# A change to a kernel

A Trainium2 kernel in raw Bass. Each change is traced through the code before it is run; then its result is given, and at the end why.

## The kernel

This version passes the check below. Parts that the changes do not touch are left out, as marked.

~~~python
from contextlib import ExitStack
import numpy as np
import concourse.bass as bass
from concourse import mybir
F32 = mybir.dt.float32
F32R = mybir.dt.float32r
ALU = mybir.AluOpType
ACT = mybir.ActivationFunctionType
AX = mybir.AxisListType.X
P = 128
STREAMS = 4
LN_EPS = 1e-5
# ... lines 13 to 19 left out
def f32(ap):
    return ap.bitcast(F32)
def decoder_layer(nc, x, ctx, ctx_t, norm_w, norm_b, qkv_wt, qk_b, v_b, proj_wt, proj_b, w_cq, b_cq, w_c, b_c,
                  w_q, b_q, wl_t, b_l, gate_t, corr, wg, wu, wd, wg_s, wu_s, wd_s, ident_in, tri8_in,
                  tri4_in, diag_in, out):
    B, L, D = x.shape
    S = ctx.shape[1]
    KB = D // P
    I = wg.shape[2]
    G = STREAMS
    NGRP = B // G
    SB = 125
    NSB = S // SB
    SP_ = S + S % 2
    TOK = G * L
    PAIRS = G // 2
    ATT_SCALE = float(1.0 / np.sqrt(L))
# ... lines 37 to 47 left out
    with outer:
        bank = [outer.enter_context(nc.psum_tensor(f"bank{n}", [P, 512], F32)) for n in range(8)]
# ... lines 50 to 52 left out
        with ExitStack() as c1:
            def sb(name, shape, dt=F32):
                return c1.enter_context(nc.sbuf_tensor(name, shape, dt))
            def sem(name):
                return c1.enter_context(nc.semaphore(name))
            v_bank = bank[4:6]
            z_bank = bank[4:6]
# ... lines 60 to 73 stand in the diff
            pb_wide, bl_wide, wc_wide = sb("pb_wide", [L, D]), sb("bl_wide", [L, D]), sb("wc_wide", [L, D])
            wcq, wq = sb("wcq", [P, KB]), sb("wq", [P, KB])
            b3, b_sum = sb("b3", [L, 3]), sb("b_sum", [L, 1])
            diag = sb("diag", [L, G, G])
# ... lines 78 to 83 left out
            h_hi, h_lo = sb("h_hi", [P, KB, TOK], F32R), sb("h_lo", [P, KB, TOK], F32R)
            v_hi, v_lo = sb("v_hi", [P, KB, TOK], F32R), sb("v_lo", [P, KB, TOK], F32R)
            op_hi = [sb(f"op_hi{j}", [P, 512], F32R) for j in range(G)]
            op_lo = [sb(f"op_lo{j}", [P, 512], F32R) for j in range(G)]
            tmp = [tmp_all[:, j, :] for j in range(G)]
            smx, ssum, sinv = sb("smx", [P, G, 2]), sb("ssum", [P, G, 2]), sb("sinv", [P, G, 2])
            x1 = sb("x1", [L, G, D])
            st2, mv2, r2a, r2 = sb("st2", [L, G, 6]), sb("mv2", [L, G, 2]), sb("r2a", [L, G]), sb("r2", [L, G])
# ... lines 92 to 97 stand in the diff
            ctxtf = sb("ctxtf", [P, G, KB, S])
            ctx_hi, ctx_lo = sb("ctx_hi", [SB, G, NSB, D], F32R), sb("ctx_lo", [SB, G, NSB, D], F32R)
            ctxt_hi, ctxt_lo = sb("ctxt_hi", [P, G, KB, SP_], F32R), sb("ctxt_lo", [P, G, KB, SP_], F32R)
            smx2, ssum2, sinv2 = sb("smx2", [L, G]), sb("ssum2", [L, G]), sb("sinv2", [L, G])
# ... lines 102 to 104 left out
            b4 = sb("b4", [L, G])
            bm = sb("bm", [L, G, G])
# ... lines 107 to 116 stand in the diff
            t_h, h_hi_ok, h_lo_ok = sem("h_transposed"), sem("h_hi_ready"), sem("h_lo_ready")
            qk_mm, qk_f_ok, qk_hi_ok, qk_lo_ok = sem("qk_product"), sem("qk_biased"), sem("qk_hi_ready"), sem("qk_lo_ready")
            v_mm, v_hi_ok, v_lo_ok = sem("v_product"), sem("v_hi_ready"), sem("v_lo_ready")
            sc_mm, smx_ok, exp_ok, sinv_ok = sem("scores_product"), sem("scores_max"), sem("scores_exp"), sem("scores_inv_sum")
            w_hi_ok, w_lo_ok = sem("probs_hi_ready"), sem("probs_lo_ready")
            g_mm, g_hi_ok, g_lo_ok = sem("probs_proj_product"), sem("probs_proj_hi"), sem("probs_proj_lo")
            ao_mm, x1_ok, st2_ok, mv2_ok = sem("attention_out"), sem("x1_ready"), sem("ln2_stats"), sem("ln2_moments")
            r2a_ok, r2_ok, c_ok, x1b_ok = sem("ln2_var_eps"), sem("ln2_rstd"), sem("c_ready"), sem("x1_biased")
            rdot_ok = sem("row_term_ready")
            t_c, ct_ok, c_hi_ok, c_lo_ok = sem("c_transposed"), sem("ct_ready"), sem("c_hi_ready"), sem("c_lo_ready")
            ctw_ok, cw_hi_ok, cw_lo_ok = sem("c_weighted"), sem("cw_hi_ready"), sem("cw_lo_ready")
            cx_hi_ok, cx_lo_ok = sem("context_hi_ready"), sem("context_lo_ready")
            s_mm, smx2_ok, exp2_ok, sinv2_ok = sem("similarity"), sem("sim_max"), sem("sim_exp"), sem("sim_inv_sum")
# ... lines 130 to 132 left out
            t_x, x_hi_ok, x_lo_ok = sem("x23_transposed"), sem("x23_hi_ready"), sem("x23_lo_ready")
            t_m, mneg_ok, mexp_ok, minv_ok, mrow_ok = sem("m_transposed"), sem("m_max"), sem("m_exp"), sem("m_inv_sum"), sem("b_att_rows")
# ... lines 135 to 142 stand in the diff
            block = c1.enter_context(nc.Block())
            @block.sync
            def _(sp):
                sp.dma_start(xt[:, :, :], x_tiles[:, 0:G, :]).then_inc(x_in, 16)
                sp.dma_start(ident[:, :], ident_in).then_inc(w_in, 16)
                sp.dma_start(nw[:, :], norm_w).then_inc(w_in, 16)
                sp.dma_start(nb[:, :], norm_b).then_inc(w_in, 16)
# ... lines 150 to 168 stand in the diff
                        sp.wait_ge(hh_ok, G * (i + 1))
                        sp.wait_ge(res0_ok, G * (i + 1))
                        sp.wait_ge(w_in, 16)
                        sp.dma_start(xt[:, :, :], x_tiles[:, bass.ds(batch + G, G), :]).then_inc(x_in, 16)
                        for j in range(G):
                            sp.wait_ge(cx_lo_ok, G * i + j + 1)
                            sp.wait_ge(w_in, 16)
                            load_context(batch + G, j)
# ... lines 177 to 185 stand in the diff
                group(NGRP - 1, True)
                sp.wait_ge(x2_st, 16 * (NGRP + 1))
            @block.tensor
            def _(pe):
                pe.wait_ge(wide, 1)
                for k in range(KB):
                    pe.matmul(m_bank[0:L, :], nb_wide[:, k, :], wqkv_f[:, k, 0:2 * D], start=(k == 0), stop=(k == KB - 1))
                for half in range(KB):
                    for k in range(KB):
# ... lines 195 to 202 stand in the diff
                        for k in range(KB):
                            t = pe.transpose(bank[j][:, k * L:(k + 1) * L], hh[:, j, k * P:(k + 1) * P], ident[0:L, 0:L])
# ... lines 205 to 207 left out
                def group(i, last_group):
                    ev = [G * i + j + 1 for j in range(G)]
                    for j in range(G):
                        pe.wait_ge(h_lo_ok, ev[j])
                        for k in range(KB):
                            t = slice(j * L, (j + 1) * L)
# ... lines 214 to 223 left out
                    def v_product(half):
                        n = slice(2 * D + half * P, 2 * D + (half + 1) * P)
                        for k in range(KB):
                            last = mm3(pe, v_bank[half][:, 0:TOK], wqkv_hi[:, k, n], wqkv_lo[:, k, n], h_hi[:, k, :], h_lo[:, k, :],
                                       k == 0, k == KB - 1)
                        last.then_inc(v_mm, 1)
                    scores(0)
                    pe.wait_ge(x2_ok, PAIRS * (i + 1))
                    v_product(0)
                    scores(1)
# ... lines 234 to 240 stand in the diff
                                n = slice(q * D + half * P, q * D + (half + 1) * P)
# ... lines 242 to 249 stand in the diff
                            n = slice(k * D, (k + 1) * D)
# ... lines 251 to 269 stand in the diff
                        for k in range(KB):
# ... lines 271 to 278 stand in the diff
                            last = pe.transpose(bank[j][0:SB, b * L:(b + 1) * L], tmp[j][0:L, b * SB:(b + 1) * SB], ident[0:L, 0:L])
                        last.then_inc(t_a, 1)
                    pe.wait_ge(m4_ok, G * (i + 1))
                    pe.transpose(m_bank[0:G, 0:L], m4[:, :], ident[0:L, 0:L]).then_inc(t_m, 1)
                    for j in range(G):
                        pe.wait_ge(a_lo_ok, ev[j])
                        for b in range(NSB):
                            t = slice(b * L, (b + 1) * L)
                            last = mm3(pe, bank[j][0:L, 0:D], op_hi[j][0:SB, t], op_lo[j][0:SB, t], ctx_hi[:, j, b, :],
                                       ctx_lo[:, j, b, :], b == 0, b == NSB - 1)
                        last.then_inc(c2q_mm, 1)
                    for j in range(2):
# ... lines 291 to 296 left out
                        if j == 0:
                            pe.transpose(m_bank[0:L, P:P + G], mrow[:, :], ident[0:G, 0:G]).then_inc(t_b, 1)
# ... lines 299 to 307 left out
                    for j in range(G):
# ... lines 309 to 311 left out
                        for k in range(2 * KB):
# ... lines 313 to 315 left out
                            if j == 0 and k == 0:
                                for h in range(KB):
                                    last = pe.transpose(m_bank[:, h * G:(h + 1) * G], q2c_row[:, h * P:(h + 1) * P], ident[0:G, 0:G])
# ... lines 319 to 322 left out
                    for j in range(G):
                        for k in range(KB):
                            last = mm3(pe, z_of(j), x4_hi[:, j, k, :], x4_lo[:, j, k, :], wl_hi[:, 3 * KB + k, :],
                                       wl_lo[:, 3 * KB + k, :], False, k == KB - 1, skip_group_check=True)
# ... lines 327 to 332 stand in the diff
            @block.scalar
            def _(act):
                def residual(g):
                    act.wait_ge(x_in, 16 * (g + 1))
# ... lines 337 to 339 left out
                    for j in range(G):
                        act.activation(res[:, j, :], xt[:, j, :], ACT.Identity, bias=ln1[:, 9, j:j + 1],
                                       scale=ln1[:, 7, j:j + 1]).then_inc(res0_ok, 1)
                def context_hi(i, j):
                    act.wait_ge(cx_in[j], 32 * (i + 1))
                    act.activation(ctxt_hi[:, j, :, 0:S], ctxtf[:, j, :, :], ACT.Copy)
                    act.activation(ctx_hi[:, j, :, :], ctxf[0:SB, j, :, :], ACT.Copy).then_inc(cx_hi_ok, 1)
                def h_high(g):
                    for j in range(G):
                        act.wait_ge(t_h, G * g + j + 1)
                        act.activation(h_hi[:, :, j * L:(j + 1) * L], bank[j][:, 0:KB * L].rearrange("p (k t) -> p k t", k=KB),
                                       ACT.Copy).then_inc(h_hi_ok, 1)
                def group(i, last):
                    ev = [G * i + j + 1 for j in range(G)]
                    def qk_high(j):
                        act.wait_ge(qk_f_ok, ev[j])
                        act.activation(op_hi[j][0:L, :], tmp[j][0:L, :], ACT.Copy).then_inc(qk_hi_ok, 1)
                    def exps(j):
# ... lines 358 to 364 stand in the diff
                        act.wait_ge(sinv_ok, ev[j])
                        for half in range(KB):
# ... lines 367 to 372 stand in the diff
                    qk_high(2)
                    qk_high(3)
                    exps(0)
                    probs_high(0)
                    exps(1)
# ... lines 378 to 400 stand in the diff
                                       accum_out=ssum2[:, j:j + 1]).then_inc(exp2_ok, 1)
                    for j in range(G):
                        act.wait_ge(t_a, ev[j])
                        act.activation(op_hi[j][0:SB, 0:NSB * L], bank[j][0:SB, 0:NSB * L], ACT.Copy).then_inc(a_hi_ok, 1)
                    act.wait_ge(mneg_ok, i + 1)
                    act.activation(mexp[:, :], m_bank[0:G, 0:L], ACT.Exp, bias=mneg[:, :], accum_out=msum[:, :]).then_inc(mexp_ok, 1)
                    for j in range(G):
                        act.wait_ge(c2q_mm, ev[j])
                        act.wait_ge(sinv2_ok, ev[j])
                        act.activation(tmp[j][0:L, 0:D], bank[j][0:L, 0:D], ACT.Copy, scale=sinv2[:, j:j + 1]).then_inc(c2q_ok, 1)
                    for j in range(G):
                        act.wait_ge(t_x, ev[j])
                        act.activation(op_hi[j][:, 0:2 * KB * L], bank[j][:, 0:2 * KB * L], ACT.Copy).then_inc(x_hi_ok, 1)
# ... lines 414 to 416 left out
                    act.activation(x4_hi[:, :, :, :], x4[:, :, :, :], ACT.Copy).then_inc(x4_hi_ok, 1)
                    if not last:
                        h_high(i + 1)
                        context_hi(i + 1, 1)
# ... lines 421 to 428 stand in the diff
                    group(i, False)
                group(NGRP - 1, True)
            @block.gpsimd
            def _(pool):
# ... lines 433 to 455 left out
                def residual_bias(g):
                    for j in range(G):
                        pool.wait_ge(res0_ok, G * g + j + 1)
                        pool.tensor_tensor(res[:, j, :], res[:, j, :], pb_wide[:, :], ALU.add).then_inc(res_ok, 1)
                def context_lo(i, j):
                    pool.wait_ge(cx_hi_ok, G * i + j + 1)
                    pool.tensor_tensor(ctxt_lo[:, j, :, 0:S], ctxtf[:, j, :, :], f32(ctxt_hi[:, j, :, 0:S]), ALU.subtract)
                    pool.tensor_tensor(ctx_lo[:, j, :, :], ctxf[0:SB, j, :, :], f32(ctx_hi[:, j, :, :]), ALU.subtract).then_inc(cx_lo_ok, 1)
                def group(i, last):
                    ev = [G * i + j + 1 for j in range(G)]
                    for j in range(G):
                        pool.wait_ge(qk_hi_ok, ev[j])
                        pool.tensor_tensor(op_lo[j][0:L, :], tmp[j][0:L, :], f32(op_hi[j][0:L, :]), ALU.subtract).then_inc(qk_lo_ok, 1)
# ... lines 469 to 485 stand in the diff
                    if not last:
# ... lines 487 to 495 stand in the diff
                    group(i, False)
                group(NGRP - 1, True)
            @block.vector
            def _(dve):
                def ln1_moments(g):
                    dve.wait_ge(x_in, 16 * (g + 1))
# ... lines 502 to 509 left out
                def normalise_h(g):
# ... lines 511 to 513 left out
                    for j in range(G):
                        dve.tensor_scalar(hh[:, j, :], xt[:, j, :], mv1[:, j, 0:1], ln1[:, 6, j:j + 1], ALU.subtract,
                                          ALU.mult).then_inc(hh_ok, 1)
                def h_low(g):
                    for j in range(G):
                        dve.wait_ge(h_hi_ok, G * g + j + 1)
                        t = slice(j * L, (j + 1) * L)
                        dve.tensor_tensor(h_lo[:, :, t], bank[j][:, 0:KB * L].rearrange("p (k t) -> p k t", k=KB),
                                          f32(h_hi[:, :, t]), ALU.subtract).then_inc(h_lo_ok, 1)
                def group(i, last):
# ... lines 524 to 532 stand in the diff
                    def probs_low(j):
                        dve.wait_ge(w_hi_ok, ev[j])
                        for half in range(KB):
                            n = slice(half * D, (half + 1) * D)
                            w = dve.scalar_tensor_tensor(op_lo[j][:, n], tmp[j][:, n], sinv[:, j, half:half + 1], f32(op_hi[j][:, n]),
                                                         ALU.mult, ALU.subtract)
                        w.then_inc(w_lo_ok, 1)
                    def x1_sum(j):
                        dve.wait_ge(ao_mm, ev[j])
                        dve.tensor_tensor(x1[:, j, :], bank[j][0:L, 0:D], res[:, j, :], ALU.add).then_inc(x1_ok, 1)
                    def x1_stats(j):
                        dve.wait_ge(x1_ok, ev[j])
                        dve.bn_stats(st2[:, j, :], x1[:, j, :]).then_inc(st2_ok, 1)
                    def x1_moments(j):
                        dve.wait_ge(st2_ok, ev[j])
                        dve.tensor_copy(held[0:L, 1 + j:2 + j], mhalf[:, 0:1])
                        dve.bn_aggr(mv2[:, j, :], st2[:, j, :]).then_inc(mv2_ok, 1)
                    def c_rows(j):
# ... lines 551 to 556 stand in the diff
                    score_max(0)
                    inv_sum(0)
# ... lines 559 to 561 left out
                    inv_sum(1)
                    score_max(3)
# ... lines 564 to 614 stand in the diff
                        dve.reciprocal(sinv2[:, j:j + 1], ssum2[:, j:j + 1]).then_inc(sinv2_ok, 1)
                    for j in range(G):
                        if j == 1:
                            dve.wait_ge(t_m, i + 1)
                            dve.reduce_max(mneg[:, :], m_bank[0:G, 0:L], AX, negate=True).then_inc(mneg_ok, 1)
                        dve.wait_ge(a_hi_ok, ev[j])
                        dve.tensor_tensor(op_lo[j][0:SB, 0:NSB * L], bank[j][0:SB, 0:NSB * L], f32(op_hi[j][0:SB, 0:NSB * L]),
                                          ALU.subtract).then_inc(a_lo_ok, 1)
# ... lines 623 to 625 left out
                    dve.tensor_scalar(mrow[:, :], mexp[:, :], minv[:, 0:1], None, ALU.mult).then_inc(mrow_ok, 1)
                    for j in range(G):
                        dve.wait_ge(c2q_ok, ev[j])
                        dve.tensor_tensor(tmp[j][0:L, D:2 * D], tmp[j][0:L, 0:D], c[:, j, :], ALU.mult).then_inc(x3_ok, 1)
                        if j == 0 and not last:
                            ln1_moments(i + 1)
                        if j == 1:
                            dve.wait_ge(t_b, i + 1)
                            dve.tensor_copy(b4[:, :], m_bank[0:L, P:P + G]).then_inc(b4_ok, 1)
                            dve.wait_ge(b4_ok, i + 1)
                            dve.tensor_tensor(bm[:, :, :], diag[:, :, :], b4[:, :].unsqueeze(2).to_broadcast([L, G, G]),
                                              ALU.mult).then_inc(bm_ok, 1)
                    for j in range(G):
                        dve.wait_ge(x_hi_ok, ev[j])
                        dve.tensor_tensor(op_lo[j][:, 0:2 * KB * L], bank[j][:, 0:2 * KB * L], f32(op_hi[j][:, 0:2 * KB * L]),
                                          ALU.subtract).then_inc(x_lo_ok, 1)
                        if j == 1:
                            dve.wait_ge(q2c_mm, i + 1)
                            dve.tensor_copy(q2c_row[:, :], m_bank[0:G, D:2 * D]).then_inc(q2cr_ok, 1)
                    dve.wait_ge(t_q, i + 1)
                    dve.tensor_copy(q2c[:, :, :], m_bank[:, 0:KB * G].rearrange("p (k g) -> p k g", k=KB)).then_inc(q2c_ok, 1)
# ... lines 647 to 653 left out
                    dve.tensor_tensor(x4_lo[:, :, :, :], x4[:, :, :, :], f32(x4_hi[:, :, :, :]), ALU.subtract).then_inc(x4_lo_ok, 1)
# ... lines 655 to 657 left out
                    for q in range(PAIRS):
                        dve.wait_ge(z_mm, PAIRS * i + q + 1)
                        dve.tensor_tensor(x1[:, 2 * q:2 * q + 2, :], z_bank[q][0:L, :].rearrange("p (g d) -> p g d", g=2),
                                          x1[:, 2 * q:2 * q + 2, :], ALU.add).then_inc(x2_ok, 1)
# ... lines 662 to 668 left out
                dve.wait_ge(x2_ok, PAIRS)
                dve.memset(f32(ctxt_hi[:, :, :, S:SP_]), 0.0).then_inc(consts, 1)
# ... lines 671 to 696 stand in the diff
        with ExitStack() as c2:
            def sb(name, shape, dt=F32):
                return c2.enter_context(nc.sbuf_tensor(name, shape, dt))
            def sem(name):
                return c2.enter_context(nc.semaphore(name))
            T = FFN_TILES
            g_bank, u_bank, y_bank, h_bank = bank[0:2], bank[2:4], bank[4:6], bank[6:8]
# ... lines 704 to 750 left out
            def _(sp):
# ... lines 752 to 755 left out
                def spread_cw(g, p):
# ... lines 757 to 759 left out
                    sp.dma_start(cw_wide[p][:, :, :], cw_dram[p].partition_broadcast(P)).then_inc(cw_in, 16)
# ... lines 761 to 765 left out
                sp.dma_start(corr_w[:, :], corr.partition_broadcast(P)).then_inc(wk_in, 16)
                sp.dma_start(tri8[:, :, :], tri8_in.partition_broadcast(P)).then_inc(wk_in, 16)
                sp.dma_start(tri4[:, :, :], tri4_in.partition_broadcast(P)).then_inc(wk_in, 16)
                sp.dma_start(gate_f[:, :, :], gate_t.rearrange("(k p) n -> p k n", p=P)).then_inc(wk_in, 16)
                for e in ORDER:
                    for half, (w, ws) in enumerate(((wg, wg_s), (wu, wu_s))):
                        src = ws if e == NEXP else w[e]
                        sp.dma_start(wgu_f[:, e, half, :, :], src.rearrange("(k p) n -> p k n", p=P)).then_inc(wx_in[e], 16)
# ... lines 774 to 877 left out
            def _(act):
                def h3_high(g, p):
                    for k in range(KB):
                        act.wait_ge(t_h3, KB * g + k + 1)
                        act.activation(h3_hi[p][:, k, :], h_bank[k][:, :], ACT.Copy).then_inc(h3_hi_ok, 1)
                def copy_logits(g):
                    act.wait_ge(lg_mm, g + 1)
                    act.activation(lgt[:, :], h_bank[0][0:2 * NEXP, :], ACT.Copy).then_inc(lgt_ok, 1)
                def exp_logits(g):
                    act.wait_ge(lg_ok, g + 1)
                    act.activation(den[:, :, :], lg[:, :, :], ACT.Exp, scale=-1.0).then_inc(eneg_ok, 1)
                def copy_cw(g):
# ... lines 890 to 892 left out
                    act.activation(cwt[:, :], h_bank[0][0:NEXP, :], ACT.Copy).then_inc(cwt_ok, 1)
                def split_high(n):
# ... lines 895 to 897 left out
                    act.activation(wd_hi[:, e, :], wd_f[:, e, :], ACT.Copy).then_inc(w_hi_ok, 1)
# ... lines 899 to 902 left out
                def act_high(g, p, n):
                    act.wait_ge(af_ok, NE * g + n + 1)
                    act.activation(a_hi[n % (AHEAD + 1)][:, :], af[(p + n) % 2][:, :], ACT.Copy).then_inc(a_hi_ok, 1)
# ... lines 906 to 937 left out
            def _(pool):
                def rstd(g):
# ... lines 940 to 942 left out
                    pool.tensor_tensor(r3a[:, :], mv3[:, :, 1], eps2[:, :], ALU.add).then_inc(r3a_ok, 1)
                    pool.wait_ge(r3a_ok, g + 1)
                    pool.tensor_tensor(r3[:, :], r3a[:, :], mhalf2[:, :], ALU.pow).then_inc(r3_ok, 1)
                def expert(g, p, n):
# ... lines 947 to 950 left out
                    pool.tensor_tensor(sg[b][:, :], sg[b][:, :], cw_wide[p][:, ORDER[n], :], ALU.mult).then_inc(sgw_ok, 1)
# ... lines 952 to 963 left out
            def _(dve):
# ... lines 965 to 974 left out
                def normalise(g):
# ... lines 976 to 979 left out
                    for t in range(T):
                        dve.tensor_scalar(h3[:, t, :], x2n[:, t, :], mv3[:, t, 0:1], r3[:, t:t + 1], ALU.subtract,
                                          ALU.mult).then_inc(h3_ok, 1)
                def h3_low(g, p):
                    for k in range(KB):
                        dve.wait_ge(h3_hi_ok, KB * g + k + 1)
                        dve.tensor_tensor(h3_lo[p][:, k, :], h_bank[k][:, :], f32(h3_hi[p][:, k, :]), ALU.subtract).then_inc(h3_lo_ok, 1)
                def sum_logits(g):
# ... lines 988 to 990 left out
                    dve.tensor_tensor(lg[:, :, :], lg2[:, :, 0:NEXP], lg2[:, :, NEXP:2 * NEXP], ALU.add).then_inc(lg_ok, 1)
# ... lines 992 to 1034 left out
                def product(g, p, n):
# ... lines 1036 to 1041 left out
                    dve.tensor_tensor(af[b][:, :], u_bank[b][:, :], sg[b][:, :], ALU.mult).then_inc(af_ok, 1)
                def act_low(g, p, n):
                    b = n % (AHEAD + 1)
                    dve.wait_ge(a_hi_ok, NE * g + n + 1)
                    dve.tensor_tensor(a_lo[b][:, :], af[(p + n) % 2][:, :], f32(a_hi[b][:, :]), ALU.subtract).then_inc(a_lo_ok, 1)
                def finish(g, p, nth):
                    dve.wait_ge(y_mm, g + 1)
                    dve.wait_ge(x2_in[p], 16 * nth)
                    for q in range(2):
                        x2q = x2t[p][:, 2 * q:2 * q + 2, :]
                        dve.tensor_tensor(x2q, y_bank[q][:, :].rearrange("p (t d) -> p t d", t=2), x2q, ALU.add).then_inc(out_ok, 1)
# ... lines 1053 to 1100 left out
def kernel(**inputs):
# ... lines 1102 to 1104 left out
    D = a["x"].shape[2]
# ... lines 1106 to 1127 left out
~~~

## The check

Each version is built for the chip and then run in the instruction-level simulator with its race detector on. The run must end, and the outputs must be finite and agree with the reference within bounds. A version can fail by a data race, a semaphore race, a deadlock, NaN or inf, wrong values, a read of memory that it has not written, or a refusal by the build. The simulator fills memory that was never written with NaN and refuses most reads of bytes that still belong to an earlier tile.

## Change 1, to the kernel above

~~~diff
--- before.py
+++ after.py
@@ -60,14 +60,13 @@
             m_bank = bank[6]
             ctxf = sb("ctxf", [P, G, NSB, D])
             tmp_all = sb("tmp", [P, G, 512])
-            staging = ctxf[:, :, :, :].rearrange("p g b d -> p (g b d)")
-            wqkv_f = staging[:, 0:3 * KB * D].rearrange("p (k n) -> p k n", k=KB)
-            wp_f = staging[:, 3 * KB * D:4 * KB * D].rearrange("p (k n) -> p k n", k=KB)
+            assert 2 * NSB == 3 * KB
+            wqkv_f = ctxf[:, 2:4, :, :].rearrange("p g b d -> p (g b d)").rearrange("p (k n) -> p k n", k=KB)
             wl_f = tmp_all[:, :, :].rearrange("p g (k n) -> p (g k) n", n=D)
             wqkv_hi, wqkv_lo = sb("wqkv_hi", [P, KB, 3 * D], F32R), sb("wqkv_lo", [P, KB, 3 * D], F32R)
             wp_hi, wp_lo = sb("wp_hi", [P, KB, D], F32R), sb("wp_lo", [P, KB, D], F32R)
             wl_hi, wl_lo = sb("wl_hi", [P, 4 * KB, D], F32R), sb("wl_lo", [P, 4 * KB, D], F32R)
-            nw, nb = sb("nw", [P, KB]), sb("nb", [P, KB])
+            nw, nb, nwq = sb("nw", [P, KB]), sb("nb", [P, KB]), sb("nwq", [P, KB])
             nb_wide = sb("nb_wide", [P, KB, L])
             qk_bias, qk_bias0 = sb("qk_bias", [L, 2 * D]), sb("qk_bias0", [L, 2 * D])
             v_bias, v_bias0 = sb("v_bias", [P, KB]), sb("v_bias0", [P, KB])
@@ -92,6 +91,7 @@
             c = sb("c", [L, G, D])
             cwc, rdot = sb("cwc", [L, D]), sb("rdot", [L, G])
             ct = sb("ct", [P, G, KB, L])
+            wp_f = ct[:, :, :, :].rearrange("p g k t -> p (g k t)")[:, 0:KB * D].rearrange("p (k n) -> p k n", k=KB)
             c_hi, c_lo = sb("c_hi", [P, G, KB, L], F32R), sb("c_lo", [P, G, KB, L], F32R)
             ctw = sb("ctw", [P, G, KB, L])
             cw_hi, cw_lo = sb("cw_hi", [P, G, KB, L], F32R), sb("cw_lo", [P, G, KB, L], F32R)
@@ -107,10 +107,12 @@
             q2c_row, q2c = sb("q2c_row", [G, D]), sb("q2c", [P, KB, G])
             x4 = ctw
             x4_hi, x4_lo = cw_hi, cw_lo
-            w_in, x_in = sem("weights_in"), sem("x_in")
+            w_in, wpl_in, late_in, x_in = sem("qkv_weights_in"), sem("proj_and_l_weights_in"), sem("constants_in"), sem("x_in")
             cx_in = [sem(f"context{j}_in") for j in range(G)]
             wide = sem("nb_widened")
-            w_split, bias_mm, bias_ok = sem("weights_split"), sem("bias_product"), sem("bias_ready")
+            nwq_ok, qk_bias_ok = sem("q_norm_scale"), sem("qk_bias_sum")
+            w_split, w2_hi_ok, w2_split = sem("qkv_weights_split"), sem("other_weights_hi"), sem("other_weights_split")
+            bias_mm, bias_ok = sem("bias_product"), sem("bias_ready")
             consts = sem("constants_set")
             st1_ok, mv1_ok, ln1_step = sem("ln1_stats"), sem("ln1_moments"), sem("ln1_scalars")
             hh_ok, res0_ok, res_ok = sem("hh_ready"), sem("residual_scaled"), sem("residual_ready")
@@ -135,8 +137,9 @@
             t_b, b4_ok, bm_ok, q2c_mm, q2cr_ok = sem("b_att_transposed"), sem("b_att_columns"), sem("b_att_masked"), sem("q2c_product"), sem("q2c_rows")
             t_q, q2c_ok, x4_ok, x4_hi_ok, x4_lo_ok = sem("q2c_transposed"), sem("q2c_ready"), sem("x4_ready"), sem("x4_hi_ready"), sem("x4_lo_ready")
             z_mm, x2_ok = sem("z_product"), sem("x2_ready")
-            smx_raw, b_sum_ok = sem("scores_max_raw"), sem("b_sum_ready")
-            NSETUP = 17
+            b_sum_ok = sem("b_sum_ready")
+            QKV_LOADS, LATE_LOADS = 6, 9
+            QKV_SPLITS = 2 * 2 * KB
             x_tiles = x.rearrange("b t d -> t b d")
             x2_tiles = x2_dram.rearrange("(b t) d -> t b d", t=L)
             LN1_STEPS = 10
@@ -150,19 +153,21 @@
                 sp.dma_start(wqkv_f[:, :, :], qkv_wt.rearrange("(k p) n -> p k n", p=P)).then_inc(w_in, 16)
                 sp.dma_start(qk_bias0[:, :], qk_b.partition_broadcast(L)).then_inc(w_in, 16)
                 sp.dma_start(v_bias0[:, :], v_b).then_inc(w_in, 16)
-                sp.dma_start(wp_f[:, :, :], proj_wt.rearrange("(k p) n -> p k n", p=P)).then_inc(w_in, 16)
-                sp.dma_start(wl_f[:, :, :], wl_t.rearrange("(k p) n -> p k n", p=P)).then_inc(w_in, 16)
-                sp.dma_start(pb_wide[:, :], proj_b.partition_broadcast(L)).then_inc(w_in, 16)
-                sp.dma_start(bl_wide[:, :], b_l.partition_broadcast(L)).then_inc(w_in, 16)
-                sp.dma_start(wc_wide[:, :], w_c.partition_broadcast(L)).then_inc(w_in, 16)
-                sp.dma_start(wcq[:, :], w_cq).then_inc(w_in, 16)
-                sp.dma_start(wq[:, :], w_q).then_inc(w_in, 16)
-                sp.dma_start(diag[:, :, :], diag_in.partition_broadcast(L)).then_inc(w_in, 16)
-                for n, b in enumerate((b_cq, b_c, b_q)):
-                    sp.dma_start(b3[:, n:n + 1], b.partition_broadcast(L)).then_inc(w_in, 16)
                 def load_context(batch, j):
                     sp.dma_start(ctxtf[:, j, :, :], ctx_t[bass.ds(batch + j, 1)].rearrange("o (k p) s -> p (o k) s", p=P)).then_inc(cx_in[j], 16)
                     sp.dma_start(ctxf[0:SB, j, :, :], ctx[bass.ds(batch + j, 1)].rearrange("o (k p) d -> p (o k) d", p=SB)).then_inc(cx_in[j], 16)
+                sp.dma_start(wp_f[:, :, :], proj_wt.rearrange("(k p) n -> p k n", p=P)).then_inc(wpl_in, 16)
+                sp.dma_start(wl_f[:, :, :], wl_t.rearrange("(k p) n -> p k n", p=P)).then_inc(wpl_in, 16)
+                load_context(0, 0)
+                load_context(0, 1)
+                sp.dma_start(pb_wide[:, :], proj_b.partition_broadcast(L)).then_inc(late_in, 16)
+                sp.dma_start(bl_wide[:, :], b_l.partition_broadcast(L)).then_inc(late_in, 16)
+                sp.dma_start(wc_wide[:, :], w_c.partition_broadcast(L)).then_inc(late_in, 16)
+                sp.dma_start(wcq[:, :], w_cq).then_inc(late_in, 16)
+                sp.dma_start(wq[:, :], w_q).then_inc(late_in, 16)
+                sp.dma_start(diag[:, :, :], diag_in.partition_broadcast(L)).then_inc(late_in, 16)
+                for n, b in enumerate((b_cq, b_c, b_q)):
+                    sp.dma_start(b3[:, n:n + 1], b.partition_broadcast(L)).then_inc(late_in, 16)
                 def group(i, last):
                     batch = sp.snap(G * i)
                     if not last:
@@ -177,9 +182,9 @@
                     sp.wait_ge(x2_ok, PAIRS * (i + 2))
                     sp.wait_ge(w_in, 16)
                     sp.dma_start(x2_tiles[:, bass.ds(batch, G), :], x1[:, :, :]).then_inc(x2_st, 16)
-                sp.wait_ge(w_split, 2 * (KB + 2))
+                sp.wait_ge(w_split, QKV_SPLITS)
                 sp.wait_ge(bias_mm, 1)
-                for j in range(G):
+                for j in range(2, G):
                     load_context(0, j)
                 with sp.Fori(0, NGRP - 1) as i:
                     group(i, False)
@@ -195,8 +200,6 @@
                         last = pe.matmul(v_bank[0][:, half:half + 1], wqkv_f[:, k, 2 * D + half * P:2 * D + (half + 1) * P],
                                          nb[:, k:k + 1], start=(k == 0), stop=(k == KB - 1))
                 last.then_inc(bias_mm, 1)
-                pe.wait_ge(bias_ok, 2)
-                pe.wait_ge(w_split, 2 * (KB + 2))
                 def turn_h(g):
                     for j in range(G):
                         pe.wait_ge(hh_ok, G * g + j + 1)
@@ -234,7 +237,8 @@
                     scores(2)
                     v_product(1)
                     scores(3)
-                    for j in range(G):
+                    pe.wait_ge(w2_split, 2)
+                    def probs_proj(j):
                         pe.wait_ge(w_lo_ok, ev[j])
                         for half in range(KB):
                             for q in range(KB):
@@ -242,8 +246,9 @@
                                 last = mm3(pe, bank[j][:, half * D:(half + 1) * D], op_hi[j][:, n], op_lo[j][:, n],
                                            wp_hi[:, q, :], wp_lo[:, q, :], q == 0, q == KB - 1)
                         last.then_inc(g_mm, 1)
-                    pe.wait_ge(v_lo_ok, KB * (i + 1))
-                    for j in range(G):
+                    def attention_out(j):
+                        if j == 0:
+                            pe.wait_ge(v_lo_ok, KB * (i + 1))
                         pe.wait_ge(g_lo_ok, ev[j])
                         t = slice(j * L, (j + 1) * L)
                         for k in range(KB):
@@ -251,19 +256,17 @@
                             last = mm3(pe, bank[j][0:L, 0:D], v_hi[:, k, t], v_lo[:, k, t], op_hi[j][:, n], op_lo[j][:, n],
                                        k == 0, k == KB - 1)
                         last.then_inc(ao_mm, 1)
-                    for j in range(G):
+                    def turn_c(j):
                         pe.wait_ge(c_ok, ev[j])
                         for k in range(KB):
                             last = pe.transpose(bank[j][:, k * L:(k + 1) * L], c[:, j, k * P:(k + 1) * P], ident[0:L, 0:L])
                         last.then_inc(t_c, 1)
                     def z_c(j):
+                        pe.wait_ge(c_lo_ok, ev[j])
                         for k in range(KB):
                             mm3(pe, z_of(j), c_hi[:, j, k, :], c_lo[:, j, k, :], wl_hi[:, k, :], wl_lo[:, k, :],
                                 k == 0 and j % 2 == 0, False, skip_group_check=True)
-                    for j in range(2):
-                        pe.wait_ge(c_lo_ok, ev[j])
-                        z_c(j)
-                    for j in range(G):
+                    def similarity(j):
                         pe.wait_ge(cw_lo_ok, ev[j])
                         pe.wait_ge(c_lo_ok, ev[j])
                         pe.wait_ge(cx_lo_ok, ev[j])
@@ -271,8 +274,26 @@
                             last = mm3(pe, bank[j][0:L, 0:SP_], cw_hi[:, j, k, :], cw_lo[:, j, k, :], ctxt_hi[:, j, k, :],
                                        ctxt_lo[:, j, k, :], k == 0, k == KB - 1)
                         last.then_inc(s_mm, 1)
-                    for j in range(2, G):
-                        z_c(j)
+                    probs_proj(0)
+                    probs_proj(1)
+                    attention_out(0)
+                    probs_proj(2)
+                    attention_out(1)
+                    probs_proj(3)
+                    attention_out(2)
+                    turn_c(0)
+                    attention_out(3)
+                    turn_c(1)
+                    z_c(0)
+                    similarity(0)
+                    turn_c(2)
+                    z_c(1)
+                    similarity(1)
+                    turn_c(3)
+                    similarity(2)
+                    similarity(3)
+                    z_c(2)
+                    z_c(3)
                     for j in range(G):
                         pe.wait_ge(exp2_ok, ev[j])
                         for b in range(NSB):
@@ -327,6 +348,8 @@
                         if j % 2:
                             last.then_inc(z_mm, 1)
                 turn_h(0)
+                pe.wait_ge(bias_ok, 2)
+                pe.wait_ge(w_split, QKV_SPLITS)
                 with pe.Fori(0, NGRP - 1) as i:
                     group(i, False)
                 group(NGRP - 1, True)
@@ -358,7 +381,7 @@
                         act.wait_ge(smx_ok, ev[j])
                         for half in range(KB):
                             n = slice(half * D, (half + 1) * D)
-                            e = act.activation(tmp[j][:, n], bank[j][:, n], ACT.Exp, bias=smx[:, j, half:half + 1], scale=ATT_SCALE,
+                            e = act.activation(tmp[j][:, n], bank[j][:, n], ACT.Exp, bias=smx[:, j, half:half + 1],
                                                accum_out=ssum[:, j, half:half + 1])
                         e.then_inc(exp_ok, 1)
                     def probs_high(j):
@@ -367,6 +390,21 @@
                             n = slice(half * D, (half + 1) * D)
                             w = act.activation(op_hi[j][:, n], tmp[j][:, n], ACT.Copy, scale=sinv[:, j, half:half + 1])
                         w.then_inc(w_hi_ok, 1)
+                    def v_high(half):
+                        act.wait_ge(v_mm, KB * i + half + 1)
+                        act.activation(v_hi[:, half, :], v_bank[half][:, 0:TOK], ACT.Identity,
+                                       bias=v_bias[:, half:half + 1]).then_inc(v_hi_ok, 1)
+                    def probs_proj_high(j):
+                        act.wait_ge(g_mm, ev[j])
+                        act.activation(op_hi[j][:, :], bank[j][:, :], ACT.Copy).then_inc(g_hi_ok, 1)
+                    def c_high(j):
+                        act.wait_ge(t_c, ev[j])
+                        tc = bank[j][:, 0:KB * L].rearrange("p (k t) -> p k t", k=KB)
+                        act.activation(ct[:, j, :, :], tc, ACT.Copy).then_inc(ct_ok, 1)
+                        act.activation(c_hi[:, j, :, :], tc, ACT.Copy).then_inc(c_hi_ok, 1)
+                    def c_weighted_high(j):
+                        act.wait_ge(ctw_ok, ev[j])
+                        act.activation(cw_hi[:, j, :, :], ctw[:, j, :, :], ACT.Copy).then_inc(cw_hi_ok, 1)
                     qk_high(0)
                     qk_high(1)
                     context_hi(i, 3)
@@ -378,23 +416,22 @@
                     exps(2)
                     probs_high(1)
                     exps(3)
+                    v_high(0)
                     probs_high(2)
+                    v_high(1)
+                    probs_proj_high(0)
                     probs_high(3)
-                    for half in range(KB):
-                        act.wait_ge(v_mm, KB * i + half + 1)
-                        act.activation(v_hi[:, half, :], v_bank[half][:, 0:TOK], ACT.Identity,
-                                       bias=v_bias[:, half:half + 1]).then_inc(v_hi_ok, 1)
-                    for j in range(G):
-                        act.wait_ge(g_mm, ev[j])
-                        act.activation(op_hi[j][:, :], bank[j][:, :], ACT.Copy).then_inc(g_hi_ok, 1)
-                    for j in range(G):
-                        act.wait_ge(t_c, ev[j])
-                        tc = bank[j][:, 0:KB * L].rearrange("p (k t) -> p k t", k=KB)
-                        act.activation(ct[:, j, :, :], tc, ACT.Copy).then_inc(ct_ok, 1)
-                        act.activation(c_hi[:, j, :, :], tc, ACT.Copy).then_inc(c_hi_ok, 1)
-                    for j in range(G):
-                        act.wait_ge(ctw_ok, ev[j])
-                        act.activation(cw_hi[:, j, :, :], ctw[:, j, :, :], ACT.Copy).then_inc(cw_hi_ok, 1)
+                    probs_proj_high(1)
+                    probs_proj_high(2)
+                    c_high(0)
+                    probs_proj_high(3)
+                    c_high(1)
+                    c_weighted_high(0)
+                    c_high(2)
+                    c_weighted_high(1)
+                    c_high(3)
+                    c_weighted_high(2)
+                    c_weighted_high(3)
                     for j in range(G):
                         act.wait_ge(smx2_ok, ev[j])
                         act.activation(tmp[j][0:L, 0:S], bank[j][0:L, 0:S], ACT.Exp, bias=smx2[:, j:j + 1],
@@ -421,8 +458,10 @@
                         context_hi(i + 1, 2)
                         residual(i + 1)
                 residual(0)
+                act.wait_ge(wpl_in, 32)
+                act.activation(wp_hi[:, :, :], wp_f[:, :, :], ACT.Copy)
+                act.activation(wl_hi[:, :, :], wl_f[:, :, :], ACT.Copy).then_inc(w2_hi_ok, 1)
                 h_high(0)
-                act.wait_ge(bias_ok, 2)
                 for j in range(3):
                     context_hi(0, j)
                 with act.Fori(0, NGRP - 1) as i:
@@ -469,17 +508,25 @@
                     context_lo(i, 2)
                     residual_bias(i)
                     context_lo(i, 3)
-                    for j in range(G):
+                    def rstd2(j):
                         pool.wait_ge(mv2_ok, ev[j])
                         pool.tensor_tensor(r2a[:, j:j + 1], mv2[:, j, 1:2], eps[:, j:j + 1], ALU.add).then_inc(r2a_ok, 1)
                         pool.wait_ge(r2a_ok, ev[j])
                         pool.tensor_tensor(r2[:, j:j + 1], r2a[:, j:j + 1], mhalf[:, j:j + 1], ALU.pow).then_inc(r2_ok, 1)
-                    for j in range(G):
+                    def c_weighted(j):
                         pool.wait_ge(ct_ok, ev[j])
                         pool.tensor_tensor(pheld[:, j:j + 1], one[:, 0:1], one[:, 0:1], ALU.add)
                         for k in range(KB):
                             w = pool.tensor_scalar(ctw[:, j, k, :], ct[:, j, k, :], wcq[:, k:k + 1], wq[:, k:k + 1], ALU.mult, ALU.add)
                         w.then_inc(ctw_ok, 1)
+                    rstd2(0)
+                    rstd2(1)
+                    rstd2(2)
+                    c_weighted(0)
+                    rstd2(3)
+                    c_weighted(1)
+                    c_weighted(2)
+                    c_weighted(3)
                     for j in range(G):
                         pool.wait_ge(c_ok, ev[j])
                         pool.tensor_tensor(x1[:, j, :], x1[:, j, :], bl_wide[:, :], ALU.add).then_inc(x1b_ok, 1)
@@ -487,9 +534,9 @@
                         ln1_scalars(i + 1)
                         context_lo(i + 1, 0)
                         context_lo(i + 1, 1)
-                pool.wait_ge(w_in, 16 * (NSETUP))
                 pool.wait_ge(consts, 6)
                 ln1_scalars(0)
+                pool.wait_ge(late_in, 16 * LATE_LOADS)
                 context_lo(0, 0)
                 context_lo(0, 1)
                 with pool.Fori(0, NGRP - 1) as i:
@@ -524,9 +571,7 @@
                     ev = [G * i + j + 1 for j in range(G)]
                     def score_max(j):
                         dve.wait_ge(sc_mm, ev[j])
-                        dve.reduce_max(ssum[:, j, :], bank[j][:, :].rearrange("p (h k) -> p h k", h=KB), AX).then_inc(smx_raw, 1)
-                        dve.wait_ge(smx_raw, ev[j])
-                        dve.tensor_scalar(smx[:, j, :], ssum[:, j, :], -ATT_SCALE, None, ALU.mult).then_inc(smx_ok, 1)
+                        dve.reduce_max(smx[:, j, :], bank[j][:, :].rearrange("p (h k) -> p h k", h=KB), AX, negate=True).then_inc(smx_ok, 1)
                     def inv_sum(j):
                         dve.wait_ge(exp_ok, ev[j])
                         dve.reciprocal(sinv[:, j, :], ssum[:, j, :]).then_inc(sinv_ok, 1)
@@ -551,6 +596,20 @@
                         dve.wait_ge(r2_ok, ev[j])
                         dve.wait_ge(mv2_ok, ev[j])
                         dve.tensor_scalar(c[:, j, :], x1[:, j, :], mv2[:, j, 0:1], r2[:, j:j + 1], ALU.subtract, ALU.mult).then_inc(c_ok, 1)
+                    def v_low(half):
+                        dve.wait_ge(v_hi_ok, KB * i + half + 1)
+                        dve.scalar_tensor_tensor(v_lo[:, half, :], v_bank[half][:, 0:TOK], v_bias[:, half:half + 1],
+                                                 f32(v_hi[:, half, :]), ALU.add, ALU.subtract).then_inc(v_lo_ok, 1)
+                    def probs_proj_low(j):
+                        dve.wait_ge(g_hi_ok, ev[j])
+                        dve.tensor_tensor(op_lo[j][:, :], bank[j][:, :], f32(op_hi[j][:, :]), ALU.subtract).then_inc(g_lo_ok, 1)
+                    def c_low(j):
+                        dve.wait_ge(c_hi_ok, ev[j])
+                        dve.tensor_tensor(c_lo[:, j, :, :], bank[j][:, 0:KB * L].rearrange("p (k t) -> p k t", k=KB),
+                                          f32(c_hi[:, j, :, :]), ALU.subtract).then_inc(c_lo_ok, 1)
+                    def c_weighted_low(j):
+                        dve.wait_ge(cw_hi_ok, ev[j])
+                        dve.tensor_tensor(cw_lo[:, j, :, :], ctw[:, j, :, :], f32(cw_hi[:, j, :, :]), ALU.subtract).then_inc(cw_lo_ok, 1)
                     for j in range(G):
                         dve.wait_ge(qk_mm, ev[j])
                         dve.tensor_tensor(tmp[j][0:L, :], bank[j][0:L, :], qk_bias[:, :], ALU.add).then_inc(qk_f_ok, 1)
@@ -564,51 +623,51 @@
                     inv_sum(2)
                     probs_low(1)
                     inv_sum(3)
+                    v_low(0)
                     probs_low(2)
+                    v_low(1)
+                    probs_proj_low(0)
                     probs_low(3)
-                    for half in range(KB):
-                        dve.wait_ge(v_hi_ok, KB * i + half + 1)
-                        dve.scalar_tensor_tensor(v_lo[:, half, :], v_bank[half][:, 0:TOK], v_bias[:, half:half + 1],
-                                                 f32(v_hi[:, half, :]), ALU.add, ALU.subtract).then_inc(v_lo_ok, 1)
-                    for j in range(G):
-                        dve.wait_ge(g_hi_ok, ev[j])
-                        dve.tensor_tensor(op_lo[j][:, :], bank[j][:, :], f32(op_hi[j][:, :]), ALU.subtract).then_inc(g_lo_ok, 1)
                     dve.wait_ge(res_ok, G * (i + 1))
                     dve.wait_ge(x2_st, 16 * (i + 1))
+                    probs_proj_low(1)
                     x1_sum(0)
+                    probs_proj_low(2)
+                    x1_stats(0)
                     x1_sum(1)
-                    x1_stats(0)
+                    x1_moments(0)
                     x1_stats(1)
-                    x1_moments(0)
+                    probs_proj_low(3)
+                    x1_moments(1)
                     x1_sum(2)
-                    x1_moments(1)
+                    c_rows(0)
                     x1_stats(2)
+                    c_rows(1)
+                    x1_moments(2)
                     x1_sum(3)
-                    c_rows(0)
-                    x1_moments(2)
+                    c_low(0)
                     x1_stats(3)
-                    c_rows(1)
+                    c_rows(2)
                     x1_moments(3)
-                    c_rows(2)
+                    c_low(1)
+                    c_weighted_low(0)
                     c_rows(3)
-                    for j in range(G):
-                        dve.wait_ge(c_hi_ok, ev[j])
-                        dve.tensor_tensor(c_lo[:, j, :, :], bank[j][:, 0:KB * L].rearrange("p (k t) -> p k t", k=KB),
-                                          f32(c_hi[:, j, :, :]), ALU.subtract).then_inc(c_lo_ok, 1)
-                    for j in range(G):
+                    c_low(2)
+                    c_weighted_low(1)
+                    c_low(3)
+                    c_weighted_low(2)
+                    c_weighted_low(3)
+                    for j in range(G):
+                        dve.wait_ge(s_mm, ev[j])
+                        dve.reduce_max(smx2[:, j:j + 1], bank[j][0:L, 0:S], AX, negate=True).then_inc(smx2_ok, 1)
+                        dve.wait_ge(c_ok, ev[j])
                         if j:
                             dve.wait_ge(rdot_ok, ev[j - 1])
-                        else:
-                            dve.wait_ge(c_ok, ev[G - 1])
                         dve.scalar_tensor_tensor(cwc[:, :], c[:, j, :], 1.0, wc_wide[:, :], ALU.mult, ALU.mult,
                                                  accum_out=rdot[:, j:j + 1]).then_inc(rdot_ok, 1)
-                        dve.wait_ge(cw_hi_ok, ev[j])
-                        dve.tensor_tensor(cw_lo[:, j, :, :], ctw[:, j, :, :], f32(cw_hi[:, j, :, :]), ALU.subtract).then_inc(cw_lo_ok, 1)
-                    for j in range(G):
-                        dve.wait_ge(s_mm, ev[j])
-                        dve.reduce_max(smx2[:, j:j + 1], bank[j][0:L, 0:S], AX, negate=True).then_inc(smx2_ok, 1)
                     for j in range(G):
                         dve.wait_ge(smx2_ok, ev[j])
+                        dve.wait_ge(rdot_ok, ev[j])
                         dve.scalar_tensor_tensor(m4[:, j:j + 1], rdot[:, j:j + 1], b_sum[:, 0:1], smx2[:, j:j + 1], ALU.add,
                                                  ALU.subtract).then_inc(m4_ok, 1)
                         dve.wait_ge(exp2_ok, ev[j])
@@ -671,26 +730,33 @@
                 dve.memset(f32(ctxt_lo[:, :, :, S:SP_]), 0.0).then_inc(consts, 1)
                 dve.wait_ge(consts, 6)
                 ln1_moments(0)
-                dve.wait_ge(w_in, 16 * (NSETUP))
+                dve.wait_ge(w_in, 16 * QKV_LOADS)
                 dve.tensor_copy(nb_wide[:, :, :], nb[:, :].unsqueeze(2).to_broadcast([P, KB, L])).then_inc(wide, 1)
+                dve.tensor_scalar(nwq[:, :], nw[:, :], ATT_SCALE, None, ALU.mult).then_inc(nwq_ok, 1)
+                dve.wait_ge(nwq_ok, 1)
+                parts = [(slice(0, D), nwq), (slice(D, 3 * D), nw)]
+                for k in range(KB):
+                    for n, scale in parts:
+                        dve.tensor_scalar(wqkv_hi[:, k, n], wqkv_f[:, k, n], scale[:, k:k + 1], None, ALU.mult).then_inc(w_split, 1)
                 normalise_h(0)
+                dve.wait_ge(w_split, QKV_SPLITS // 2)
                 for k in range(KB):
-                    dve.tensor_scalar(wqkv_hi[:, k, :], wqkv_f[:, k, :], nw[:, k:k + 1], None, ALU.mult).then_inc(w_split, 1)
-                dve.tensor_copy(wp_hi[:, :, :], wp_f[:, :, :]).then_inc(w_split, 1)
-                dve.tensor_copy(wl_hi[:, :, :], wl_f[:, :, :]).then_inc(w_split, 1)
-                dve.wait_ge(w_split, KB + 2)
-                for k in range(KB):
-                    dve.scalar_tensor_tensor(wqkv_lo[:, k, :], wqkv_f[:, k, :], nw[:, k:k + 1], f32(wqkv_hi[:, k, :]), ALU.mult,
-                                             ALU.subtract).then_inc(w_split, 1)
-                dve.tensor_tensor(wp_lo[:, :, :], wp_f[:, :, :], f32(wp_hi[:, :, :]), ALU.subtract).then_inc(w_split, 1)
-                dve.tensor_tensor(wl_lo[:, :, :], wl_f[:, :, :], f32(wl_hi[:, :, :]), ALU.subtract).then_inc(w_split, 1)
+                    for n, scale in parts:
+                        dve.scalar_tensor_tensor(wqkv_lo[:, k, n], wqkv_f[:, k, n], scale[:, k:k + 1], f32(wqkv_hi[:, k, n]),
+                                                 ALU.mult, ALU.subtract).then_inc(w_split, 1)
+                dve.wait_ge(bias_mm, 1)
+                dve.tensor_tensor(qk_bias[:, :], m_bank[0:L, :], qk_bias0[:, :], ALU.add).then_inc(qk_bias_ok, 1)
+                dve.tensor_tensor(v_bias[:, :], v_bank[0][:, 0:KB], v_bias0[:, :], ALU.add).then_inc(bias_ok, 1)
+                dve.wait_ge(qk_bias_ok, 1)
+                dve.tensor_scalar(qk_bias[:, 0:D], qk_bias[:, 0:D], ATT_SCALE, None, ALU.mult).then_inc(bias_ok, 1)
+                h_low(0)
+                dve.wait_ge(bias_ok, 2)
+                dve.wait_ge(w2_hi_ok, 1)
+                dve.tensor_tensor(wp_lo[:, :, :], wp_f[:, :, :], f32(wp_hi[:, :, :]), ALU.subtract).then_inc(w2_split, 1)
+                dve.tensor_tensor(wl_lo[:, :, :], wl_f[:, :, :], f32(wl_hi[:, :, :]), ALU.subtract).then_inc(w2_split, 1)
+                dve.wait_ge(late_in, 16 * LATE_LOADS)
                 dve.reduce_sum(b_sum[:, :], b3[:, :], AX).then_inc(b_sum_ok, 1)
                 dve.wait_ge(b_sum_ok, 1)
-                dve.wait_ge(bias_mm, 1)
-                dve.tensor_tensor(qk_bias[:, :], m_bank[0:L, :], qk_bias0[:, :], ALU.add).then_inc(bias_ok, 1)
-                dve.tensor_tensor(v_bias[:, :], v_bank[0][:, 0:KB], v_bias0[:, :], ALU.add).then_inc(bias_ok, 1)
-                dve.wait_ge(bias_ok, 2)
-                h_low(0)
                 with dve.Fori(0, NGRP - 1) as i:
                     group(i, False)
                 group(NGRP - 1, True)
~~~

### Trace

1. Hunks, in order.
 - Staging: `wqkv_f` moves to `ctxf[:, 2:4]`; `wp_f` leaves `ctxf`; `nwq` is new.
 - `wp_f` becomes a view of `ct`.
 - Semaphores: `w_in` is divided into `w_in`, `wpl_in` and `late_in`. New ones are `nwq_ok`, `qk_bias_ok`, `w2_hi_ok` and `w2_split`. `smx_raw` goes. Constants are QKV_LOADS 6, LATE_LOADS 9 and QKV_SPLITS 2\*2\*KB.
 - Sync: loads are reordered, and contexts 0 and 1 load early, 2 and 3 late.
 - PE: the `bias_ok`/`w_split` waits move after `turn_h(0)`; the phases from `probs_proj` to `z_c` are interleaved over banks 0-5.
 - ACT: `exps` loses its scale; the phases are interleaved; the prologue makes `wp_hi` and `wl_hi`.
 - Pool: `rstd2` and `c_weighted` are interleaved; the prologue waits on `late_in`.
 - DVE: `score_max` is one instruction; the phases are interleaved; the prologue splits with `nwq` and scales the q bias.

2. Shapes. The assert `2 * NSB == 3 * KB` together with `SB = 125` fits KB=2, NSB=3, D=256, S=375. `ctxf[:, 2:4]` holds 2\*3\*256 = 1536 elements, equal to KB\*3D = 1536. `wl_f` takes 4\*512 = 2048 = 8\*256. `wp_f` needs 512 of the 8\*L elements of `ct`, so L must be at least 64. The value of L is not printed, and `bank[j][:, 0:2 * KB * L]` permits up to 128. The new `nwq` holds 8 bytes per partition; no space sum is made here.

3. Load counts. On `w_in`: ident, nw, nb, wqkv_f, qk_bias0, v_bias0 = 6, wait 96. On `wpl_in`: 2, wait 32. On `late_in`: pb, bl, wc, wcq, wq, diag and three b3 columns = 9, wait 144. Each wait asks for the full total, so partial DMA increments cannot meet it. Sync's later `sp.wait_ge(w_in, 16)` stands behind `sp.wait_ge(w_split, QKV_SPLITS)`, which follows DVE's wait for 96.

4. Can early context loads overwrite staging? Contexts 0 and 1 write `ctxf[0:SB, 0:2]`, disjoint from `ctxf[:, 2:4]`. Contexts 2 and 3 wait for `w_split` 8 (4 hi + 4 lo) and `bias_mm` 1, which cover the DVE and PE readers of `wqkv_f`. Closed.

5. Readers of `wp_f` (= `ct`). ACT's `wp_hi` copy and DVE's `wp_lo` precede `w2_split` = 2. PE waits for that before `probs_proj(0)`, hence before any `turn_c`, and ACT's first write of `ct` waits for `t_c`. `wl_f` (= `tmp`) is read by ACT before `w2_hi_ok` and by DVE before its own `b_sum_ok` wait; the first `tmp` write is DVE's later `qk_f` add. `wp_hi` carries no increment, but the following `wl_hi` on the same engine does, and the Trainium skill's PSUM page states that ScalarE is strict FIFO.

6. Removed waits. ACT loses `bias_ok`, yet its first `v_bias` read follows `v_mm`, and PE waits `bias_ok` 2 before the group. PE's earlier `turn_h(0)` writes banks 0-3, while DVE's bias reads use banks 6 and 4. Pool's `pb_wide`, `wcq` and `wq` reads follow `late_in`. `ln1_scalars` is not printed, so its operands cannot be checked; its wait on `consts` stays.

7. Arithmetic. The q columns carry `nw*ATT_SCALE` in hi and lo, and `qk_bias[:, 0:D]` is scaled after `qk_bias_ok`. The score product then carries the scale once, and `smx` = -max matches the unscaled exp. `nwq_ok` orders `nwq`, and `w_split` 4 orders the hi reads in the lo pass. `ssum` is now written by ACT alone, after `smx_ok`, which DVE issues after the previous trip's reciprocal.

8. Interleaving, group 0, ev = [1,2,3,4], run over four queues.
 - PE: pp0, pp1, ao0, pp2, ao1, pp3, ao2, turn_c0, ao3, turn_c1, ...
 - ACT: v_high0, ph2, v_high1, pph0, ph3, pph1, pph2, c_high0, pph3, c_high1, ...
 - DVE: v_low0, pl2, v_low1, ppl0, pl3, ppl1, x1_sum0, ppl2, x1_stats0, x1_sum1, x1_moments0, x1_stats1, ppl3, x1_moments1, x1_sum2, c_rows0, ...
 - Pool: rstd2(0), rstd2(1), rstd2(2), c_weighted(0), ...

9. First part of that run. pp0 needs `w_lo_ok` 1, available early. ACT raises `g_hi_ok` to 1, DVE `g_lo_ok` to 1. ACT's ph3 lets DVE finish pl3. pph1 and ppl1 bring `g_lo_ok` to 2. ao0 has `v_lo_ok` 2 and `g_lo_ok` 1, so x1_sum0 runs. pp2, pph2 and ppl2 give `g_lo_ok` 3. ao1, x1_sum1, x1_moments0 and x1_stats1 run. PE completes pp3 (`g_mm` = 4) and ao2 (`g_lo_ok` 3 suffices).

10. Next part. DVE stands at `probs_proj_low(3)`: `dve.wait_ge(g_hi_ok, ev[j])`, threshold 4, value 3. The fourth increment comes from ACT's `probs_proj_high(3)`. Has ACT reached it? The diff puts `c_high(0)` between `probs_proj_high(2)` and `probs_proj_high(3)`, and it opens with `act.wait_ge(t_c, ev[j])`, threshold 1, value 0.

11. Who raises `t_c`? Only PE's `turn_c(0)`, which has `pe.wait_ge(c_ok, ev[j])`, threshold 1. `c_ok` is raised only by DVE's `c_rows`, and `c_rows(0)` stands after `probs_proj_low(3)`, `x1_moments(1)` and `x1_sum(2)` in the DVE list. Could another increment open it? In group 0 `c_ok` starts at 0, `mv2_ok` is 1, and Pool's rstd2(0) has raised `r2_ok` to 1; neither touches `c_ok`.

12. The cycle is DVE `probs_proj_low(3)` → ACT `probs_proj_high(3)` behind `c_high(0)` → PE `turn_c(0)` → DVE `c_rows(0)` behind `probs_proj_low(3)`. Each queue issues in program order; the 64-deep PE queue may pull weight loads ahead, but not matmuls, and no queue passes its own wait. No timing breaks the cycle.

13. Remaining places, briefly. `z_c(0)` overwrites bank 4 only after ao0's `v_lo_ok` wait. `similarity(j)` writes bank j after `c_lo_ok`, so both readers of the transpose are done. In the DVE tail, `c_ok` is waited before `c` is read and `rdot_ok` before `m4`. None of these would fail earlier.

14. Weighing. Staging, counts and bank reuse close on printed lines. The cycle in steps 10-12 is certain on every schedule, in the first group, before any output is stored. The forecast is that the run stops with DVE, ACT and PE waiting on `g_hi_ok`, `t_c` and `c_ok`.

Verdict before the run: it deadlocks (chance of passing: 2 in 100).

### Result

The version deadlocked.

~~~text
DeadlockException: Deadlock detected!
simulate(): machine quiescent with 65 timeline(s) still parked — deadlock:
  core 0 I-1111: parked on SemWait { wait: SyncWait { sync_type: semaphore, id: 152, ant_name: Some("c_transposed"), wait_mode: sem_ge_reg, wait_value: None, wait_reg: Some("Activation_tmp_1047") }, receive_overhead_ns: 8 }
  core 0 I-1395: parked on SemWait { wait: SyncWait { sync_type: semaphore, id: 146, ant_name: Some("ln2_moments"), wait_mode: sem_ge_reg, wait_value: None, wait_reg: Some("Pool_tmp_1364") }, receive_overhead_ns: 35 }
[cut]
~~~

## Trying a fix

Steps 10 to 12 found this fault. The message shows Activation parked on `c_transposed`, which fits `c_high(0)`, and Pool on `ln2_moments`, starved behind DVE; the rest is cut. The repair must issue `probs_proj_high(3)` before `c_high(0)`, the one swapped pair.

~~~diff
--- before.py
+++ after.py
@@ -424,6 +424,6 @@
                     probs_proj_high(1)
                     probs_proj_high(2)
+                    probs_proj_high(3)
                     c_high(0)
-                    probs_proj_high(3)
                     c_high(1)
                     c_weighted_high(0)
~~~

`probs_proj_high(3)` needs only `g_mm` 4, and PE's `probs_proj(3)` needs neither `t_c` nor `c_ok`. DVE then passes `probs_proj_low(3)` and reaches `c_rows(0)`. The later order also closes: `turn_c(2)` follows `similarity(0)`, fed by `c_weighted_low(0)`, and `turn_c(3)` follows `similarity(1)`, fed by `c_weighted_low(1)`. No count or space changes. The remaining risk is a race or a wrong value in prologue or group code that the deadlock hid. Chance of passing: 88 in 100.

The patched version passed the check.

The run confirms that the swap cures the deadlock in the simulator; the patched version was not run on a chip. It gives up issuing `c_high(0)` ahead of `probs_proj_high(3)` on ACT and keeps the rest of the change. "The repair must issue" is too strong: moving DVE's `probs_proj_low(3)` between `c_rows(0)` and `x1_sum(3)` also breaks the cycle on the printed lines; no run tested that place.

## Why change 1 failed

The deciding rule comes from the code: a wait must not stand ahead, on its own queue, of an increment that it depends on through the other queues. Before the change, ACT ran all four copies that wait for `g_mm` ahead of its first wait for `t_c`, and that protected these lines. The Trainium skill's PSUM page gives ScalarE and VectorE strict FIFO queues and completes matmuls in program order, so a chip would hang too (not run).

The trace in hindsight. The forecast was right. Steps 10 to 12 decided it, with counts recounted from the printed queue orders. Step 11's `mv2_ok` of 1 also accounts for Pool's wait, which step 14 did not list.

Step 6 left `ln1_scalars` open because its lines are not printed. That doubt did not bear on the deadlock, and the patched version keeps the same prologue and passes. Steps 3 to 5 and 7, on load counts, staging and scaling, agree with that pass. No second fault showed.

To carry over. When per-item phases are interleaved across in-order engine queues, write out each queue and follow every newly advanced wait back through its producers. None of them may depend on an increment that stands later on the waiting queue.
